# A change to a kernel

A Trainium2 kernel in Tile for eight cores. Each change is traced through the code before it is run; then its result is given, and at the end why.

## The inputs

From the reference program:

~~~python
kernel_name = 'mk_seq_preln_d1_jaxref_r8_404764'
~~~

The reference program's inputs, by name, type and shape, before any split over the cores:

~~~text
L0_attn_hidden_states: bfloat16 [2, 2048, 128]
L0_attn_rel_pos: bfloat16 [1]
L0_attn_Wq: bfloat16 [128, 128]
L0_attn_Wk: bfloat16 [128, 128]
L0_attn_Wv: bfloat16 [128, 128]
L0_attn_Wo: bfloat16 [128, 128]
L0_ffn_Wg: bfloat16 [128, 8]
L0_ffn_W1: bfloat16 [8, 128, 256]
L0_ffn_W2: bfloat16 [8, 256, 128]
~~~

## The kernel

This version passes the check below.

~~~python
import numpy as np
import ml_dtypes
import concourse.bass as bass
from concourse import mybir
from concourse.masks import make_identity
N_HEADS = 8
SEG = 512
NT = 4
EPS = 1e-5
A = mybir.AluOpType
F = mybir.ActivationFunctionType
AX = mybir.AxisListType
BF = mybir.dt.bfloat16
FP = mybir.dt.float32
def input_shard_spec():
    return {"L0_attn_hidden_states": ("core_a", ("core_b", "hbm"), None)}
def _tables():
    gamma = 1.0 - np.exp2(-5.0 - np.arange(N_HEADS, dtype=np.float64))
    i = np.arange(64)
    diff = i[None, :] - i[:, None]
    amask = np.zeros((2, 64, 4, 64))
    for g in range(4):
        for par in range(2):
            amask[par, :, g, :] = np.where(diff >= 0, 0.25 * gamma[2 * g + par] ** np.maximum(diff, 0), 0.0)
    gh = np.repeat(gamma, 16)
    t = np.arange(SEG)
    kdec = gh[None, None, :] ** (-(128 * np.arange(NT)[None, :, None] + np.arange(128)[:, None, None] + 1.0))
    qdec = 0.25 * gh[:, None] ** (t[None, :] + 1.0)
    par_row = (np.arange(128) // 16) % 2
    smask = (par_row[:, None] == (np.arange(32) // 16)[None, :]).astype(np.float64)
    head = np.arange(128) // 16
    bmask = (head[:, None] == head[None, :]).astype(np.float64)
    kt_ = np.concatenate([kdec.reshape(128, -1), smask], axis=1)
    qt_ = np.concatenate([qdec, amask.reshape(128, -1), bmask], axis=1)
    coef = np.zeros((8, 128, 8, 128))
    for p in range(8):
        for r in range(8):
            if r // 4 == p // 4 and r < p:
                coef[p, np.arange(128), r, np.arange(128)] = gh ** (SEG * (p - r))
    return [a.astype(ml_dtypes.bfloat16) for a in (kt_, qt_, coef.reshape(8, 128, 1024))]
def kernel(tc, ins, outs):
    nc = tc.nc
    E = mybir.EngineType
    with tc.sbuf_pool(name="sb", bufs=1) as sb, tc.psum_pool(name="ps", bufs=2) as ps, tc.manual_schedule(
            engines={E.PE, E.DVE, E.Activation, E.Pool, E.SP}):
        allst = sb.tile([128, 8, 32], BF, name="allst")
        ev = [sb.tile([128, 8, 256], BF, name=f"ev{h}") for h in range(2)]
        with tc.collective(replica_groups=[list(range(8))], shared_outs=[allst[:], ev[0][:], ev[1][:]], sems=3) as cc:
            _body(tc, nc, ins, outs[0], sb, ps, cc, allst, ev)
def _body(tc, nc, ins, out, sb, ps, cc, allst, ev):
    x = ins["L0_attn_hidden_states"]
    kt_np, qt_np, ct_np = _tables()
    ktab = nc.inline_tensor(kt_np)
    qtab = nc.inline_tensor(qt_np)
    ctab = nc.inline_tensor(ct_np)
    V, S, G, T = nc.vector, nc.scalar, nc.gpsimd, nc.tensor
    if True:
        def bank(tag, dt=FP):
            return ps.tile([128, 512], dt, name="bank" + tag, tag=tag, bufs=4 if tag == "A" else 2)
        xb = sb.tile([128, NT, 128], BF, name="xb")
        nc.sync.dma_start(out=xb[:], in_=x[0].rearrange("(n p) d -> p n d", p=128))
        wr = sb.tile([128, 3, 128], BF, name="wr")
        nc.sync.dma_start(out=wr[:, 0, :], in_=ins["L0_attn_Wk"][:, :])
        nc.sync.dma_start(out=wr[:, 1, :], in_=ins["L0_attn_Wv"][:, :])
        kta = sb.tile([128, 544], BF, name="kta")
        nc.sync.dma_start(out=kta[:], in_=ktab[:, :])
        kdec = kta[:, 0:512]
        smask = kta[:, 512:544]
        nc.sync.dma_start(out=wr[:, 2, :], in_=ins["L0_attn_Wq"][:, :])
        qta = sb.tile([128, 896], BF, name="qta")
        nc.sync.dma_start(out=qta[:], in_=qtab[:, :])
        qdec = qta[:, 0:512]
        amask = qta[:, 512:768].rearrange("p (g c) -> p g c", g=4)
        bmask = qta[:, 768:896]
        wo = sb.tile([128, 128], BF, name="wo")
        nc.sync.dma_start(out=wo[:], in_=ins["L0_attn_Wo"][:, :])
        pid = nc.sync.partition_id()
        diag = sb.tile([128, 8, 128], BF, name="diag")
        nc.sync.dma_start(out=diag[:].rearrange("p r m -> p (r m)"),
                          in_=ctab[bass.ds(pid, 1), :, :].rearrange("o p r -> p (o r)"))
        wg = sb.tile([128, 8], BF, name="wg")
        nc.sync.dma_start(out=wg[:], in_=ins["L0_ffn_Wg"][:, :])
        w1 = sb.tile([128, 8, 128, 2], BF, name="w1")
        w2 = sb.tile([128, 8, 2, 128], BF, name="w2")
        w1f = w1[:].rearrange("p e q k -> p e (q k)")
        w2f = w2[:].rearrange("p e k d -> p e (k d)")
        w1d = ins["L0_ffn_W1"].rearrange("e d h -> d e h")
        w2d = ins["L0_ffn_W2"].rearrange("e (p k) d -> p e (k d)", k=2)
        def load(dst, src, q):
            nc.sync.dma_start(out=dst[:, 2 * q:2 * q + 2, :], in_=src[:, 2 * q:2 * q + 2, :])
        for q in range(4):
            load(w1f, w1d, q)
            load(w2f, w2d, q)
        S.preload_act_table_set("natural_log_exp_and_others")
        idb = sb.tile([128, 128], BF, name="idb")
        make_identity(nc, idb[:])
        ones = sb.tile([128, 1], BF, name="ones")
        G.memset(ones[:], 1.0 / 128)
        epsc = sb.tile([128, 1], FP, name="epsc")
        G.memset(epsc[:], EPS)
        vd = sb.tile([128, 8, 128], BF, name="vd")
        V.memset(vd[:], 0.0)
        cmat = sb.tile([128, 128], BF, name="cmat")
        V.tensor_scalar(cmat[:], idb[:], -1.0 / 128, None, op0=A.add)
        st = sb.tile([128, NT, 6], FP, name="st")
        mv = sb.tile([128, NT, 2], FP, name="mv")
        lnv = sb.tile([128, NT], FP, name="lnv")
        rs1 = sb.tile([128, NT], FP, name="rs1")
        xn = sb.tile([128, NT, 128], BF, name="xn")
        xr = sb.tile([128, 512], BF, name="xr")
        xt = sb.tile([128, 512], BF, name="xt")
        xrp = bank("B", BF)
        for n in range(NT):
            T.transpose(xrp[:, n * 128:(n + 1) * 128], xb[:, n, :], idb[:])
        for h in range(2):
            hs = slice(2 * h, 2 * h + 2)
            for n in (2 * h, 2 * h + 1):
                V.bn_stats(st[:, n, :], xb[:, n, :])
            for n in (2 * h, 2 * h + 1):
                V.bn_aggr(mv[:, n, :], st[:, n, :])
            S.activation(lnv[:, hs], mv[:, hs, 1], F.Ln, bias=epsc[:])
            S.activation(rs1[:, hs], lnv[:, hs], F.Exp, scale=-0.5)
        for h in range(2):
            b = bank("A", BF)
            for k in range(2):
                n = 2 * h + k
                V.tensor_scalar(xn[:, n, :], xb[:, n, :], mv[:, n, 0:1], rs1[:, n:n + 1], op0=A.subtract, op1=A.mult)
                T.transpose(b[:, k * 128:(k + 1) * 128], xn[:, n, :], idb[:])
            S.copy(xt[:, 256 * h:256 * h + 256], b[:, 0:256])
        pmask = sb.tile([128, 2], FP, name="pmask")
        G.tensor_copy(pmask[:], smask[:, 0:32:16])
        kd = sb.tile([128, NT, 128], BF, name="kd")
        vn = sb.tile([128, NT, 128], BF, name="vn")
        kb = bank("C")
        vb = bank("C")
        for n in range(NT):
            ns = slice(n * 128, n * 128 + 128)
            T.matmul(kb[:, ns], xt[:, ns], wr[:, 0, :], start=True, stop=True)
            T.matmul(vb[:, ns], xt[:, ns], wr[:, 1, :], start=True, stop=True)
        V.tensor_tensor(kd[:].rearrange("p n d -> p (n d)"), kb[:], kdec, op=A.mult)
        S.copy(vn[:].rearrange("p n d -> p (n d)"), vb[:])
        ktb = bank("A")
        T.matmul(ktb[:], wr[:, 0, :], xt[:], start=True, stop=True)
        kt2 = sb.tile([128, 8, 2, 64], BF, name="kt2")
        S.activation(kt2[:, :, 0, :], ktb[:].rearrange("p (c j) -> p c j", c=8), F.Copy, scale=pmask[:, 0:1])
        V.tensor_scalar(kt2[:, :, 1, :], ktb[:].rearrange("p (c j) -> p c j", c=8), pmask[:, 1:2], None, op0=A.mult)
        cgs = [slice(32 * g, 32 * g + 32) for g in range(4)]
        qtb = bank("A")
        s4 = bank("A")
        for n in range(NT):
            for g in range(4):
                T.matmul(s4[cgs[g], 0:32], kd[:, n, cgs[g]], vn[:, n, cgs[g]], start=(n == 0), stop=(n == NT - 1),
                         tile_position=(0, 32 * g))
        lst = sb.tile([128, 32], BF, name="lst")
        V.tensor_tensor(lst[:], s4[:, 0:32], smask, op=A.mult)
        inc0 = cc.remote_dma_broadcast_einops(allst[:], lst[:], remote_sem=cc.sems[0], repeat="R p f -> S p R f")
        cc.wait_inc(cc.sems[0], inc0, acquire=[allst[:]])
        T.matmul(qtb[:], wr[:, 2, :], xt[:], start=True, stop=True)
        q = sb.tile([128, 512], BF, name="q")
        S.copy(q[:], qtb[:])
        qd = sb.tile([128, 512], BF, name="qd")
        G.tensor_tensor(qd[:], q[:], qdec, op=A.mult)
        vdb = bank("B")
        for c in range(8):
            for par in range(2):
                T.matmul(vdb[64 * par:64 * par + 64, c * 64:c * 64 + 64], xt[:, c * 64:c * 64 + 64],
                         wr[:, 1, :].rearrange("p (g r e) -> p g r e", g=4, r=2)[:, :, par, :], start=True, stop=True,
                         tile_position=(0, 64 * par))
        for par in range(2):
            rows = slice(64 * par, 64 * par + 64)
            S.copy(vd[rows].rearrange("p c (g r e) -> p (c g) r e", g=4, r=2)[:, :, par, :],
                   vdb[rows, :].rearrange("p (c e) -> p c e", e=16))
        ab = [bank("A") for _ in range(4)]
        att = sb.tile([128, 4, 8, 64], BF, name="att")
        for g in range(4):
            for c in range(8):
                T.matmul(ab[g][:, c * 64:c * 64 + 64], kt2[cgs[g], c, :, :].rearrange("p a j -> p (a j)"),
                         q[cgs[g], c * 64:c * 64 + 64], start=True, stop=True, tile_position=(32 * g, 0))
        tb = bank("C")
        hb_ = bank("C")
        for n in range(3):
            T.matmul(tb[:, n * 128:n * 128 + 128], kd[:, n, :], vn[:, n, :], start=True, stop=True)
        for n in range(NT):
            T.matmul(hb_[:, n * 128:n * 128 + 128], kd[0:64, n, :], vn[0:64, n, :], start=True, stop=True)
        def mask_att(g):
            m = amask[:, g, :].unsqueeze(1).to_broadcast([128, 8, 64])
            if g == 3:
                raw = sb.tile([128, 8, 64], BF, name="raw")
                S.copy(raw[:].rearrange("p c i -> p (c i)"), ab[g][:])
                G.tensor_tensor(att[:, g], raw[:], m, op=A.mult)
            else:
                V.tensor_tensor(att[:, g], ab[g][:].rearrange("p (c i) -> p c i", c=8), m, op=A.mult)
        mask_att(0)
        mask_att(1)
        mask_att(3)
        mask_att(2)
        ssb = sb.tile([128, 7, 128], BF, name="ssb")
        V.tensor_tensor(ssb[:, 0:3, :], tb[:, 0:384].rearrange("p (m c) -> p m c", m=3),
                        bmask.unsqueeze(1).to_broadcast([128, 3, 128]), op=A.mult)
        V.tensor_tensor(ssb[:, 3:7, :], hb_[:].rearrange("p (m c) -> p m c", m=4),
                        bmask.unsqueeze(1).to_broadcast([128, 4, 128]), op=A.mult)
        S.copy(xr[:], xrp[:, 0:512])
        ob = bank("B")
        for g in range(4):
            for c in range(8):
                T.matmul(ob[cgs[g], c * 64:c * 64 + 64], vd[:, c, cgs[g]], att[:, g, c, :], start=(c == 0), stop=False,
                         tile_position=(0, 32 * g))
        for n in range(3):
            T.matmul(ob[:, 128 * n + 128:512], ssb[:, n, :], qd[:, 128 * n + 128:512], start=False, stop=False)
        for n in range(NT):
            hs = slice(n * 128 + 64, n * 128 + 128)
            T.matmul(ob[:, hs], ssb[:, 3 + n, :], qd[:, hs], start=False, stop=False)
        sip = bank("B")
        for r in range(8):
            T.matmul(sip[:, 0:32], diag[:, r, :], allst[:, r, :], start=(r == 0), stop=(r == 7))
        sin = sb.tile([128, 4, 32], BF, name="sin")
        V.tensor_tensor(sin[:], sip[:, 0:32].unsqueeze(1).to_broadcast([128, 4, 32]),
                        bmask.rearrange("p (g c) -> p g c", g=4), op=A.mult)
        T.matmul(ob[:], sin[:].rearrange("p g c -> p (g c)"), qd[:], start=False, stop=True)
        o = sb.tile([128, 512], BF, name="o")
        S.copy(o[:, 0:256], ob[:, 0:256])
        V.tensor_copy(o[:, 256:512], ob[:, 256:512])
        wsum = sb.tile([128, 1], FP, name="wsum")
        V.tensor_reduce(wsum[:], wo[:], axis=AX.X, op=A.add)
        wob = sb.tile([128, 1], BF, name="wob")
        V.tensor_scalar(wob[:], wsum[:], -1.0 / 128, None, op0=A.mult)
        x2b = sb.tile([128, 2, 256], BF, name="x2b")
        x2l = sb.tile([128, 2, 256], BF, name="x2l")
        x2q = sb.tile([128, 2, 256], BF, name="x2q")
        for h in range(2):
            hs = slice(256 * h, 256 * h + 256)
            b = bank("A")
            T.matmul(b[:, 0:256], cmat[:], xr[:, hs], start=True, stop=False)
            T.matmul(b[:, 0:256], wo[:], o[:, hs], start=False, stop=False)
            T.matmul(b[:, 0:256], wob[:, 0:1].to_broadcast([128, 128]), o[:, hs], start=False, stop=True)
            S.copy(x2b[:, h, :], b[:, 0:256])
            V.scalar_tensor_tensor(x2l[:, h, :], b[:, 0:256], 1.0, x2b[:, h, :], op0=A.mult, op1=A.subtract)
            G.tensor_tensor(x2q[:, h, :], x2b[:, h, :], x2b[:, h, :], op=A.mult)
        ops = [bank("C"), bank("C")]
        cw = sb.tile([128, 2, 8, 2], FP, name="cw")
        def gate():
            gb = bank("B")
            for n in range(NT):
                h, k = n // 2, n % 2
                c = slice(k * 128, k * 128 + 128)
                T.matmul(gb[:, n * 8:n * 8 + 8], x2b[:, h, c], wg[:], start=True, stop=False)
                T.matmul(gb[:, n * 8:n * 8 + 8], x2l[:, h, c], wg[:], start=False, stop=True)
            for n in range(NT):
                h, k = n // 2, n % 2
                c = slice(k * 128, k * 128 + 128)
                T.matmul(gb[:, 32 + n:33 + n], x2q[:, h, c], ones[:], start=True, stop=True)
            t4 = [128, NT]
            t48 = [128, NT, 8]
            def tl(shape, name):
                return sb.tile(shape, FP, name=name)
            l2, g2, r22 = [tl(t4, "g" + str(i)) for i in range(3)]
            S.activation(l2[:], gb[:, 32:36], F.Ln, bias=epsc[:])
            S.activation(g2[:], l2[:], F.Exp, scale=-0.5)
            S.activation(r22[:], l2[:], F.Exp, scale=-1.0)
            z, mx, zs, ex, sel, pm = [tl(t48, "h" + str(i)) for i in range(6)]
            V.tensor_tensor(z[:], gb[:, 0:32].rearrange("p (n e) -> p n e", e=8),
                            g2[:].unsqueeze(2).to_broadcast(t48), op=A.mult)
            for n in range(NT):
                V.max(mx[:, n, :], z[:, n, :])
            V.tensor_tensor(zs[:], z[:], mx[:, :, 0:1].to_broadcast(t48), op=A.subtract)
            S.activation(ex[:], zs[:], F.Exp)
            V.tensor_tensor(sel[:], z[:], mx[:, :, 1:2].to_broadcast(t48), op=A.is_ge)
            V.tensor_tensor(pm[:], ex[:], sel[:], op=A.mult)
            ssum, tsum, den, rd, rr = [tl(t4, "i" + str(i)) for i in range(5)]
            V.tensor_reduce(ssum[:], ex[:], axis=AX.X, op=A.add)
            V.tensor_reduce(tsum[:], pm[:], axis=AX.X, op=A.add)
            V.scalar_tensor_tensor(den[:], ssum[:], 1e-8, tsum[:], op0=A.mult, op1=A.add)
            V.reciprocal(rd[:], den[:])
            V.tensor_tensor(rr[:], rd[:], r22[:], op=A.mult)
            V.tensor_tensor(cw[:].rearrange("p h e k -> p h k e"),
                            pm[:].rearrange("p (h k) e -> p h k e", h=2),
                            rr[:].rearrange("p (h k) -> p h k", h=2).unsqueeze(3).to_broadcast([128, 2, 2, 8]), op=A.mult)
        steps = [(h, e) for h in range(2) for e in range(8)]
        rsq = {}
        ybs = {}
        ycs = {}
        def s_w1(s):
            h, e = steps[s]
            hb = bank("A")
            for k in range(2):
                T.matmul(hb[:, k * 256:k * 256 + 256], w1[:, e, :, k], x2b[:, h, :], start=True, stop=True)
            r = sb.tile([128, 512], BF, name="r", tag="r", bufs=4)
            S.activation(r[:], hb[:], F.Relu)
            rsq[s] = r
        def s_sq(s):
            r2 = sb.tile([128, 512], BF, name="r2", tag="r2", bufs=4)
            eng = G if s % 16 in POOL_SQ else V
            eng.tensor_tensor(r2[:], rsq[s][:], rsq[s][:], op=A.mult)
            rsq[s] = r2
        def s_w2(s):
            h, e = steps[s]
            if e % 2 == 0:
                ybs[s // 2] = bank("B")
            yb = ybs[s // 2]
            for k in range(2):
                c0 = ((e % 2) * 2 + k) * 128
                for hh in range(2):
                    T.matmul(yb[:, c0:c0 + 128], rsq[s][:, hh * 256 + k * 128:hh * 256 + k * 128 + 128], w2[:, e, hh, :],
                             start=(hh == 0), stop=(hh == 1))
            if e % 2 == 1:
                yc = sb.tile([128, 4, 128], BF, name="yc", tag="yc", bufs=2)
                V.tensor_tensor(yc[:], yb[:].rearrange("p (a d) -> p a d", a=4),
                                cw[:, h, e - 1:e + 1, :].rearrange("p e k -> p (e k)").unsqueeze(2).to_broadcast([128, 4, 128]), op=A.mult)
                ycs[s // 2] = yc
        def s_sum(p):
            h, ep = p // 4, p % 4
            for de in range(2):
                T.matmul(ops[h][:, 0:256], idb[:], ycs[p][:, 2 * de:2 * de + 2, :].rearrange("p a d -> p (a d)"),
                         start=False, stop=(ep == 3 and de == 1))
        def s_attn(h):
            for k in range(2):
                n = 2 * h + k
                T.matmul(ops[h][:, k * 128:k * 128 + 128], o[:, n * 128:n * 128 + 128], wo[:], start=(k == 0), stop=False)
        def s_fin(h):
            fin = sb.tile([128, 2, 128], BF, name=f"fin{h}")
            V.tensor_tensor(fin[:], ops[h][:, 0:256].rearrange("p (k d) -> p k d", k=2), xb[:, 2 * h:2 * h + 2, :], op=A.add)
            inc = cc.remote_dma_broadcast_einops(ev[h][:], fin[:].rearrange("p a d -> p (a d)"), remote_sem=cc.sems[1 + h],
                                                 repeat="R p f -> S p R f")
            cc.wait_inc(cc.sems[1 + h], inc, acquire=[ev[h][:]])
            od = out.rearrange("b (s h n p) d -> h b s p n d", s=4, h=2, n=2, p=128)
            for b in range(2):
                for s in range(4):
                    nc.sync.dma_start(out=od[h, b, s], in_=ev[h][:, b * 4 + s, :].rearrange("p (n d) -> p n d", n=2))
        POOL_SQ = (0, 1, 4, 7, 10, 12)
        L1, L2, L3 = 1, 3, 5
        for t in range(16 + L3 + 1):
            if t < 16:
                s_w1(t)
            if t == 1:
                gate()
                s_attn(0)
                s_attn(1)
            if 0 <= t - L1 < 16:
                s_sq(t - L1)
            if 0 <= t - L2 < 16:
                s_w2(t - L2)
            if 0 <= t - L3 < 16 and (t - L3) % 2 == 1:
                s_sum((t - L3) // 2)
                if (t - L3) % 8 == 7:
                    s_fin((t - L3) // 8)
~~~

## The check

Each version is built for the chip and then run in the instruction-level simulator with its race detector on. The run must end, and the outputs must be finite and agree with the reference within bounds. A version can fail by a data race, a semaphore race, a deadlock, NaN or inf, wrong values, a read of memory that it has not written, or a refusal by the build. The simulator fills memory that was never written with NaN and refuses most reads of bytes that still belong to an earlier tile. Tile gives a tile its slot at its first write; tiles of one tag take their slots in the order in which the code first writes them, while other ready work may be reordered; a deadlock over slots is found when the kernel is built.

## Change 1, to the kernel above

~~~diff
--- before.py
+++ after.py
@@ -28,10 +28,8 @@
     qdec = 0.25 * gh[:, None] ** (t[None, :] + 1.0)
     par_row = (np.arange(128) // 16) % 2
     smask = (par_row[:, None] == (np.arange(32) // 16)[None, :]).astype(np.float64)
-    head = np.arange(128) // 16
-    bmask = (head[:, None] == head[None, :]).astype(np.float64)
     kt_ = np.concatenate([kdec.reshape(128, -1), smask], axis=1)
-    qt_ = np.concatenate([qdec, amask.reshape(128, -1), bmask], axis=1)
+    qt_ = np.concatenate([qdec, amask.reshape(128, -1)], axis=1)
     coef = np.zeros((8, 128, 8, 128))
     for p in range(8):
         for r in range(8):
@@ -67,30 +65,27 @@
         kdec = kta[:, 0:512]
         smask = kta[:, 512:544]
         nc.sync.dma_start(out=wr[:, 2, :], in_=ins["L0_attn_Wq"][:, :])
-        qta = sb.tile([128, 896], BF, name="qta")
+        qta = sb.tile([128, 768], BF, name="qta")
         nc.sync.dma_start(out=qta[:], in_=qtab[:, :])
         qdec = qta[:, 0:512]
         amask = qta[:, 512:768].rearrange("p (g c) -> p g c", g=4)
-        bmask = qta[:, 768:896]
         wo = sb.tile([128, 128], BF, name="wo")
         nc.sync.dma_start(out=wo[:], in_=ins["L0_attn_Wo"][:, :])
+        w1 = sb.tile([128, 8, 128, 2], BF, name="w1")
+        w2 = sb.tile([128, 8, 2, 128], BF, name="w2")
+        nc.sync.dma_start(out=w1[:].rearrange("p e q k -> p e (q k)"), in_=ins["L0_ffn_W1"].rearrange("e d h -> d e h"))
+        w2f = w2[:].rearrange("p e k d -> p e (k d)")
+        w2d = ins["L0_ffn_W2"].rearrange("e (p k) d -> p e (k d)", k=2)
+        for z in range(2):
+            nc.sync.dma_start(out=w2f[:, 4 * z:4 * z + 4, :], in_=w2d[:, 4 * z:4 * z + 4, :])
+        wg = sb.tile([128, 8], BF, name="wg")
+        nc.sync.dma_start(out=wg[:], in_=ins["L0_ffn_Wg"][:, :])
         pid = nc.sync.partition_id()
         diag = sb.tile([128, 8, 128], BF, name="diag")
         nc.sync.dma_start(out=diag[:].rearrange("p r m -> p (r m)"),
                           in_=ctab[bass.ds(pid, 1), :, :].rearrange("o p r -> p (o r)"))
-        wg = sb.tile([128, 8], BF, name="wg")
-        nc.sync.dma_start(out=wg[:], in_=ins["L0_ffn_Wg"][:, :])
-        w1 = sb.tile([128, 8, 128, 2], BF, name="w1")
-        w2 = sb.tile([128, 8, 2, 128], BF, name="w2")
-        w1f = w1[:].rearrange("p e q k -> p e (q k)")
-        w2f = w2[:].rearrange("p e k d -> p e (k d)")
-        w1d = ins["L0_ffn_W1"].rearrange("e d h -> d e h")
-        w2d = ins["L0_ffn_W2"].rearrange("e (p k) d -> p e (k d)", k=2)
-        def load(dst, src, q):
-            nc.sync.dma_start(out=dst[:, 2 * q:2 * q + 2, :], in_=src[:, 2 * q:2 * q + 2, :])
-        for q in range(4):
-            load(w1f, w1d, q)
-            load(w2f, w2d, q)
+        xp = sb.tile([128, 2, 256], BF, name="xp")
+        nc.sync.dma_start(out=xp[:], in_=x[0].rearrange("(h p k) d -> p h (k d)", h=2, k=2))
         S.preload_act_table_set("natural_log_exp_and_others")
         idb = sb.tile([128, 128], BF, name="idb")
         make_identity(nc, idb[:])
@@ -100,18 +95,22 @@
         G.memset(epsc[:], EPS)
         vd = sb.tile([128, 8, 128], BF, name="vd")
         V.memset(vd[:], 0.0)
-        cmat = sb.tile([128, 128], BF, name="cmat")
-        V.tensor_scalar(cmat[:], idb[:], -1.0 / 128, None, op0=A.add)
+        wke = sb.tile([128, 2, 128], BF, name="wke")
+        G.memset(wke[:], 0.0)
+        wbk = bank("B")
+        def warm(n, cols=512):
+            for _ in range(n):
+                T.matmul(wbk[:, 0:cols], vd[:, 0, :], vd[:].rearrange("p c e -> p (c e)")[:, 0:cols], start=True, stop=True)
+        warm(9)
         st = sb.tile([128, NT, 6], FP, name="st")
         mv = sb.tile([128, NT, 2], FP, name="mv")
         lnv = sb.tile([128, NT], FP, name="lnv")
         rs1 = sb.tile([128, NT], FP, name="rs1")
         xn = sb.tile([128, NT, 128], BF, name="xn")
-        xr = sb.tile([128, 512], BF, name="xr")
         xt = sb.tile([128, 512], BF, name="xt")
-        xrp = bank("B", BF)
-        for n in range(NT):
-            T.transpose(xrp[:, n * 128:(n + 1) * 128], xb[:, n, :], idb[:])
+        for par in range(2):
+            G.tensor_copy(wke[:, par, :].rearrange("p (g r e) -> p g r e", g=4, r=2)[:, :, par, :],
+                          wr[:, 0, :].rearrange("p (g r e) -> p g r e", g=4, r=2)[:, :, par, :])
         for h in range(2):
             hs = slice(2 * h, 2 * h + 2)
             for n in (2 * h, 2 * h + 1):
@@ -127,8 +126,16 @@
                 V.tensor_scalar(xn[:, n, :], xb[:, n, :], mv[:, n, 0:1], rs1[:, n:n + 1], op0=A.subtract, op1=A.mult)
                 T.transpose(b[:, k * 128:(k + 1) * 128], xn[:, n, :], idb[:])
             S.copy(xt[:, 256 * h:256 * h + 256], b[:, 0:256])
-        pmask = sb.tile([128, 2], FP, name="pmask")
-        G.tensor_copy(pmask[:], smask[:, 0:32:16])
+        nm = sb.tile([128, NT], FP, name="nm")
+        nmh = sb.tile([128, NT], BF, name="nmh")
+        nml = sb.tile([128, NT], BF, name="nml")
+        G.tensor_scalar(nm[:], mv[:, :, 0], -1.0, None, op0=A.mult)
+        G.tensor_copy(nmh[:], nm[:])
+        G.tensor_tensor(nml[:], nm[:], nmh[:], op=A.subtract)
+        wsum = sb.tile([128, 1], FP, name="wsum")
+        V.tensor_reduce(wsum[:], wo[:], axis=AX.X, op=A.add)
+        wob = sb.tile([128, 1], BF, name="wob")
+        V.tensor_scalar(wob[:], wsum[:], -1.0 / 128, None, op0=A.mult)
         kd = sb.tile([128, NT, 128], BF, name="kd")
         vn = sb.tile([128, NT, 128], BF, name="vn")
         kb = bank("C")
@@ -139,13 +146,18 @@
             T.matmul(vb[:, ns], xt[:, ns], wr[:, 1, :], start=True, stop=True)
         V.tensor_tensor(kd[:].rearrange("p n d -> p (n d)"), kb[:], kdec, op=A.mult)
         S.copy(vn[:].rearrange("p n d -> p (n d)"), vb[:])
-        ktb = bank("A")
-        T.matmul(ktb[:], wr[:, 0, :], xt[:], start=True, stop=True)
         kt2 = sb.tile([128, 8, 2, 64], BF, name="kt2")
-        S.activation(kt2[:, :, 0, :], ktb[:].rearrange("p (c j) -> p c j", c=8), F.Copy, scale=pmask[:, 0:1])
-        V.tensor_scalar(kt2[:, :, 1, :], ktb[:].rearrange("p (c j) -> p c j", c=8), pmask[:, 1:2], None, op0=A.mult)
+        ktb = []
+        for par in range(2):
+            ktb.append(bank("A"))
+            T.matmul(ktb[par][:], wke[:, par, :], xt[:], start=True, stop=True)
+        V.tensor_copy(kt2[:, :, 1, :], ktb[1][:].rearrange("p (c j) -> p c j", c=8))
+        S.copy(kt2[:, :, 0, :], ktb[0][:].rearrange("p (c j) -> p c j", c=8))
         cgs = [slice(32 * g, 32 * g + 32) for g in range(4)]
         qtb = bank("A")
+        T.matmul(qtb[:], wr[:, 2, :], xt[:], start=True, stop=True)
+        q = sb.tile([128, 512], BF, name="q")
+        S.copy(q[:], qtb[:])
         s4 = bank("A")
         for n in range(NT):
             for g in range(4):
@@ -155,126 +167,120 @@
         V.tensor_tensor(lst[:], s4[:, 0:32], smask, op=A.mult)
         inc0 = cc.remote_dma_broadcast_einops(allst[:], lst[:], remote_sem=cc.sems[0], repeat="R p f -> S p R f")
         cc.wait_inc(cc.sems[0], inc0, acquire=[allst[:]])
-        T.matmul(qtb[:], wr[:, 2, :], xt[:], start=True, stop=True)
-        q = sb.tile([128, 512], BF, name="q")
-        S.copy(q[:], qtb[:])
+        for par in range(2):
+            for cp in range(2):
+                rows = slice(64 * par, 64 * par + 64)
+                src = slice(64 * cp, 64 * cp + 64)
+                G.tensor_copy(vd[rows].rearrange("p (n c) (g r e) -> p n c g r e", c=2, g=4, r=2)[:, :, cp, :, par, :],
+                              vn[src].rearrange("p n (g r e) -> p n g r e", g=4, r=2)[:, :, :, par, :])
         qd = sb.tile([128, 512], BF, name="qd")
         G.tensor_tensor(qd[:], q[:], qdec, op=A.mult)
-        vdb = bank("B")
-        for c in range(8):
-            for par in range(2):
-                T.matmul(vdb[64 * par:64 * par + 64, c * 64:c * 64 + 64], xt[:, c * 64:c * 64 + 64],
-                         wr[:, 1, :].rearrange("p (g r e) -> p g r e", g=4, r=2)[:, :, par, :], start=True, stop=True,
-                         tile_position=(0, 64 * par))
-        for par in range(2):
-            rows = slice(64 * par, 64 * par + 64)
-            S.copy(vd[rows].rearrange("p c (g r e) -> p (c g) r e", g=4, r=2)[:, :, par, :],
-                   vdb[rows, :].rearrange("p (c e) -> p c e", e=16))
+        tb = bank("C")
+        for n in range(3):
+            for g in range(4):
+                T.matmul(tb[cgs[g], n * 32:n * 32 + 32], kd[:, n, cgs[g]], vn[:, n, cgs[g]], start=True, stop=True,
+                         tile_position=(0, 32 * g))
+        for n in range(NT):
+            for g in range(4):
+                T.matmul(tb[cgs[g], 96 + n * 32:128 + n * 32], kd[0:64, n, cgs[g]], vn[0:64, n, cgs[g]], start=True,
+                         stop=True, tile_position=(0, 32 * g))
+        ssb = sb.tile([128, 7, 32], BF, name="ssb")
+        V.tensor_tensor(ssb[:], tb[:, 0:224].rearrange("p (m c) -> p m c", m=7),
+                        smask.unsqueeze(1).to_broadcast([128, 7, 32]), op=A.mult)
         ab = [bank("A") for _ in range(4)]
         att = sb.tile([128, 4, 8, 64], BF, name="att")
         for g in range(4):
             for c in range(8):
                 T.matmul(ab[g][:, c * 64:c * 64 + 64], kt2[cgs[g], c, :, :].rearrange("p a j -> p (a j)"),
                          q[cgs[g], c * 64:c * 64 + 64], start=True, stop=True, tile_position=(32 * g, 0))
-        tb = bank("C")
-        hb_ = bank("C")
-        for n in range(3):
-            T.matmul(tb[:, n * 128:n * 128 + 128], kd[:, n, :], vn[:, n, :], start=True, stop=True)
-        for n in range(NT):
-            T.matmul(hb_[:, n * 128:n * 128 + 128], kd[0:64, n, :], vn[0:64, n, :], start=True, stop=True)
-        def mask_att(g):
-            m = amask[:, g, :].unsqueeze(1).to_broadcast([128, 8, 64])
-            if g == 3:
-                raw = sb.tile([128, 8, 64], BF, name="raw")
-                S.copy(raw[:].rearrange("p c i -> p (c i)"), ab[g][:])
-                G.tensor_tensor(att[:, g], raw[:], m, op=A.mult)
-            else:
-                V.tensor_tensor(att[:, g], ab[g][:].rearrange("p (c i) -> p c i", c=8), m, op=A.mult)
-        mask_att(0)
-        mask_att(1)
-        mask_att(3)
-        mask_att(2)
-        ssb = sb.tile([128, 7, 128], BF, name="ssb")
-        V.tensor_tensor(ssb[:, 0:3, :], tb[:, 0:384].rearrange("p (m c) -> p m c", m=3),
-                        bmask.unsqueeze(1).to_broadcast([128, 3, 128]), op=A.mult)
-        V.tensor_tensor(ssb[:, 3:7, :], hb_[:].rearrange("p (m c) -> p m c", m=4),
-                        bmask.unsqueeze(1).to_broadcast([128, 4, 128]), op=A.mult)
-        S.copy(xr[:], xrp[:, 0:512])
+        raw = sb.tile([128, 2, 8, 64], BF, name="raw")
+        am = [amask[:, g, :].unsqueeze(1).to_broadcast([128, 8, 64]) for g in range(4)]
+        for g in range(2):
+            V.tensor_tensor(att[:, g], ab[g][:].rearrange("p (c i) -> p c i", c=8), am[g], op=A.mult)
+            S.copy(raw[:, g].rearrange("p c i -> p (c i)"), ab[2 + g][:])
+        for g in range(2, 4):
+            V.tensor_tensor(att[:, g], raw[:, g - 2], am[g], op=A.mult)
+        x2p = [bank("A"), bank("A")]
+        for n in range(NT):
+            dst = x2p[n // 2][:, (n % 2) * 128:(n % 2) * 128 + 128]
+            T.matmul(dst, xb[:, n, :], idb[:], start=(n % 2 == 0), stop=False)
+            T.matmul(dst, nmh[:, n:n + 1].to_broadcast([128, 128]), idb[:], start=False, stop=False)
+            T.matmul(dst, nml[:, n:n + 1].to_broadcast([128, 128]), idb[:], start=False, stop=False)
         ob = bank("B")
         for g in range(4):
             for c in range(8):
                 T.matmul(ob[cgs[g], c * 64:c * 64 + 64], vd[:, c, cgs[g]], att[:, g, c, :], start=(c == 0), stop=False,
                          tile_position=(0, 32 * g))
+        def inter(w, lo, hi, last=False):
+            for g in range(4):
+                T.matmul(ob[cgs[g], lo:hi], w[cgs[g], :], qd[cgs[g], lo:hi], start=False, stop=last,
+                         tile_position=(32 * g, 32 * g))
         for n in range(3):
-            T.matmul(ob[:, 128 * n + 128:512], ssb[:, n, :], qd[:, 128 * n + 128:512], start=False, stop=False)
-        for n in range(NT):
-            hs = slice(n * 128 + 64, n * 128 + 128)
-            T.matmul(ob[:, hs], ssb[:, 3 + n, :], qd[:, hs], start=False, stop=False)
+            inter(ssb[:, n, :], 128 * n + 128, 512)
+        for n in range(NT):
+            inter(ssb[:, 3 + n, :], n * 128 + 64, n * 128 + 128)
         sip = bank("B")
         for r in range(8):
             T.matmul(sip[:, 0:32], diag[:, r, :], allst[:, r, :], start=(r == 0), stop=(r == 7))
-        sin = sb.tile([128, 4, 32], BF, name="sin")
-        V.tensor_tensor(sin[:], sip[:, 0:32].unsqueeze(1).to_broadcast([128, 4, 32]),
-                        bmask.rearrange("p (g c) -> p g c", g=4), op=A.mult)
-        T.matmul(ob[:], sin[:].rearrange("p g c -> p (g c)"), qd[:], start=False, stop=True)
+        sin = sb.tile([128, 32], BF, name="sin")
+        V.tensor_copy(sin[:], sip[:, 0:32])
+        inter(sin[:], 0, 512, True)
         o = sb.tile([128, 512], BF, name="o")
         S.copy(o[:, 0:256], ob[:, 0:256])
-        V.tensor_copy(o[:, 256:512], ob[:, 256:512])
-        wsum = sb.tile([128, 1], FP, name="wsum")
-        V.tensor_reduce(wsum[:], wo[:], axis=AX.X, op=A.add)
-        wob = sb.tile([128, 1], BF, name="wob")
-        V.tensor_scalar(wob[:], wsum[:], -1.0 / 128, None, op0=A.mult)
+        S.copy(o[:, 256:512], ob[:, 256:512])
         x2b = sb.tile([128, 2, 256], BF, name="x2b")
         x2l = sb.tile([128, 2, 256], BF, name="x2l")
         x2q = sb.tile([128, 2, 256], BF, name="x2q")
         for h in range(2):
             hs = slice(256 * h, 256 * h + 256)
-            b = bank("A")
-            T.matmul(b[:, 0:256], cmat[:], xr[:, hs], start=True, stop=False)
+            b = x2p[h]
             T.matmul(b[:, 0:256], wo[:], o[:, hs], start=False, stop=False)
             T.matmul(b[:, 0:256], wob[:, 0:1].to_broadcast([128, 128]), o[:, hs], start=False, stop=True)
             S.copy(x2b[:, h, :], b[:, 0:256])
+            V.tensor_tensor(x2q[:, h, :], x2b[:, h, :], x2b[:, h, :], op=A.mult)
             V.scalar_tensor_tensor(x2l[:, h, :], b[:, 0:256], 1.0, x2b[:, h, :], op0=A.mult, op1=A.subtract)
-            G.tensor_tensor(x2q[:, h, :], x2b[:, h, :], x2b[:, h, :], op=A.mult)
         ops = [bank("C"), bank("C")]
         cw = sb.tile([128, 2, 8, 2], FP, name="cw")
+        t4 = [128, NT]
+        t48 = [128, NT, 8]
+        def tl(shape, name):
+            return sb.tile(shape, FP, name=name)
+        l2, g2, r22 = [tl(t4, "g" + str(i)) for i in range(3)]
+        zc, zs, mx, ex, sel, pm = [tl(t48, "h" + str(i)) for i in range(6)]
+        ssum, tsum, den, rd, rr = [tl(t4, "i" + str(i)) for i in range(5)]
         def gate():
             gb = bank("B")
             for n in range(NT):
                 h, k = n // 2, n % 2
-                c = slice(k * 128, k * 128 + 128)
-                T.matmul(gb[:, n * 8:n * 8 + 8], x2b[:, h, c], wg[:], start=True, stop=False)
-                T.matmul(gb[:, n * 8:n * 8 + 8], x2l[:, h, c], wg[:], start=False, stop=True)
+                T.matmul(gb[:, 32 + n:33 + n], x2q[:, h, k:256:2], ones[:], start=True, stop=True)
             for n in range(NT):
                 h, k = n // 2, n % 2
-                c = slice(k * 128, k * 128 + 128)
-                T.matmul(gb[:, 32 + n:33 + n], x2q[:, h, c], ones[:], start=True, stop=True)
-            t4 = [128, NT]
-            t48 = [128, NT, 8]
-            def tl(shape, name):
-                return sb.tile(shape, FP, name=name)
-            l2, g2, r22 = [tl(t4, "g" + str(i)) for i in range(3)]
+                T.matmul(gb[:, n * 8:n * 8 + 8], x2b[:, h, k:256:2], wg[:], start=True, stop=False)
+                T.matmul(gb[:, n * 8:n * 8 + 8], x2l[:, h, k:256:2], wg[:], start=False, stop=True)
+            lg = gb[:, 0:32].rearrange("p (n e) -> p n e", e=8)
             S.activation(l2[:], gb[:, 32:36], F.Ln, bias=epsc[:])
             S.activation(g2[:], l2[:], F.Exp, scale=-0.5)
             S.activation(r22[:], l2[:], F.Exp, scale=-1.0)
-            z, mx, zs, ex, sel, pm = [tl(t48, "h" + str(i)) for i in range(6)]
-            V.tensor_tensor(z[:], gb[:, 0:32].rearrange("p (n e) -> p n e", e=8),
-                            g2[:].unsqueeze(2).to_broadcast(t48), op=A.mult)
             for n in range(NT):
-                V.max(mx[:, n, :], z[:, n, :])
-            V.tensor_tensor(zs[:], z[:], mx[:, :, 0:1].to_broadcast(t48), op=A.subtract)
+                V.max(mx[:, n, :], lg[:, n, :])
+            V.tensor_tensor(zc[:], lg, mx[:, :, 0:1].to_broadcast(t48), op=A.subtract)
+            V.tensor_tensor(sel[:], lg, mx[:, :, 1:2].to_broadcast(t48), op=A.is_ge)
+            V.tensor_tensor(zs[:], zc[:], g2[:].unsqueeze(2).to_broadcast(t48), op=A.mult)
+            yield
             S.activation(ex[:], zs[:], F.Exp)
-            V.tensor_tensor(sel[:], z[:], mx[:, :, 1:2].to_broadcast(t48), op=A.is_ge)
+            yield
+            V.tensor_reduce(ssum[:], ex[:], axis=AX.X, op=A.add)
             V.tensor_tensor(pm[:], ex[:], sel[:], op=A.mult)
-            ssum, tsum, den, rd, rr = [tl(t4, "i" + str(i)) for i in range(5)]
-            V.tensor_reduce(ssum[:], ex[:], axis=AX.X, op=A.add)
             V.tensor_reduce(tsum[:], pm[:], axis=AX.X, op=A.add)
+            yield
             V.scalar_tensor_tensor(den[:], ssum[:], 1e-8, tsum[:], op0=A.mult, op1=A.add)
             V.reciprocal(rd[:], den[:])
             V.tensor_tensor(rr[:], rd[:], r22[:], op=A.mult)
+            yield
             V.tensor_tensor(cw[:].rearrange("p h e k -> p h k e"),
                             pm[:].rearrange("p (h k) e -> p h k e", h=2),
                             rr[:].rearrange("p (h k) -> p h k", h=2).unsqueeze(3).to_broadcast([128, 2, 2, 8]), op=A.mult)
+            yield
         steps = [(h, e) for h in range(2) for e in range(8)]
         rsq = {}
         ybs = {}
@@ -300,8 +306,11 @@
             for k in range(2):
                 c0 = ((e % 2) * 2 + k) * 128
                 for hh in range(2):
-                    T.matmul(yb[:, c0:c0 + 128], rsq[s][:, hh * 256 + k * 128:hh * 256 + k * 128 + 128], w2[:, e, hh, :],
+                    T.matmul(yb[:, c0:c0 + 128], rsq[s][:, hh * 256 + k:hh * 256 + 256:2], w2[:, e, hh, :],
                              start=(hh == 0), stop=(hh == 1))
+        def s_yc(s):
+            h, e = steps[s]
+            yb = ybs[s // 2]
             if e % 2 == 1:
                 yc = sb.tile([128, 4, 128], BF, name="yc", tag="yc", bufs=2)
                 V.tensor_tensor(yc[:], yb[:].rearrange("p (a d) -> p a d", a=4),
@@ -315,30 +324,36 @@
         def s_attn(h):
             for k in range(2):
                 n = 2 * h + k
-                T.matmul(ops[h][:, k * 128:k * 128 + 128], o[:, n * 128:n * 128 + 128], wo[:], start=(k == 0), stop=False)
+                T.matmul(ops[h][:, k * 128:k * 128 + 128], o[:, h * 256 + k:h * 256 + 256:2], wo[:], start=(k == 0), stop=False)
         def s_fin(h):
-            fin = sb.tile([128, 2, 128], BF, name=f"fin{h}")
-            V.tensor_tensor(fin[:], ops[h][:, 0:256].rearrange("p (k d) -> p k d", k=2), xb[:, 2 * h:2 * h + 2, :], op=A.add)
-            inc = cc.remote_dma_broadcast_einops(ev[h][:], fin[:].rearrange("p a d -> p (a d)"), remote_sem=cc.sems[1 + h],
+            fin = sb.tile([128, 256], BF, name=f"fin{h}")
+            V.tensor_tensor(fin[:], ops[h][:, 0:256], xp[:, h, :], op=A.add)
+            inc = cc.remote_dma_broadcast_einops(ev[h][:], fin[:], remote_sem=cc.sems[1 + h],
                                                  repeat="R p f -> S p R f")
             cc.wait_inc(cc.sems[1 + h], inc, acquire=[ev[h][:]])
-            od = out.rearrange("b (s h n p) d -> h b s p n d", s=4, h=2, n=2, p=128)
-            for b in range(2):
-                for s in range(4):
-                    nc.sync.dma_start(out=od[h, b, s], in_=ev[h][:, b * 4 + s, :].rearrange("p (n d) -> p n d", n=2))
-        POOL_SQ = (0, 1, 4, 7, 10, 12)
-        L1, L2, L3 = 1, 3, 5
+            od = out.rearrange("b (s h p k) d -> h p (b s) (k d)", s=4, h=2, k=2)
+            for z in range(2):
+                nc.sync.dma_start(out=od[h, :, 4 * z:4 * z + 4, :], in_=ev[h][:, 4 * z:4 * z + 4, :])
+        POOL_SQ = (0, 3, 6, 9, 12)
+        gt = gate()
+        L1, L2, L3 = 1, 3, 6
         for t in range(16 + L3 + 1):
             if t < 16:
                 s_w1(t)
             if t == 1:
-                gate()
+                next(gt)
                 s_attn(0)
                 s_attn(1)
             if 0 <= t - L1 < 16:
                 s_sq(t - L1)
+            if 2 <= t <= 4:
+                next(gt)
+            if t == 4:
+                next(gt)
             if 0 <= t - L2 < 16:
                 s_w2(t - L2)
+            if 0 <= t - L2 - 1 < 16:
+                s_yc(t - L2 - 1)
             if 0 <= t - L3 < 16 and (t - L3) % 2 == 1:
                 s_sum((t - L3) // 2)
                 if (t - L3) % 8 == 7:
~~~

### Trace

1. The hunks in the diff's order.
 - `_tables`: `bmask` goes; `qt_` is 512+256 = 768 columns.
 - Loads: `qta` is [128,768]; `w1` is loaded by one DMA and `w2` by two; `wg` and `diag` move; `xp` is new.
 - Setup: `cmat`, `xr`, `xrp` go; `wke`, `wbk` (tag B) and `warm(9)` arrive.
 - Statistics: `pmask` goes; `nm`, `nmh`, `nml` are new; `wsum`/`wob` move up.
 - Keys: two `ktb` banks (tag A); the `qtb` matmul and `q` copy move before `s4`.
 - `vd` is filled by Pool copies from `vn`; `vdb` goes.
 - `tb` holds 224 columns, `ssb` is [128,7,32]; `hb_` goes.
 - Masks go through `raw`; `x2p` takes two A banks.
 - `inter` writes `ob` at `tile_position=(32*g, 32*g)`; `sin` is [128,32].
 - `gate` is a generator; `s_yc` is split off; L3 = 6; tokens pair as 2p+k; output takes two DMAs per half.

2. Removed names. `bmask`, `cmat`, `xr`, `xrp`, `pmask`, `vdb`, `hb_` have no remaining reader: `ssb` now uses `smask`, `sin` is a plain copy, x2 starts from `x2p`. `amask` is `qta[:, 512:768]`, the last 256 columns of the 768, so the shapes agree.

3. Tag B, two slots. The order of first writes is `wbk`, `ob`, `sip`, `gb`, then `yb0`... `wbk` is written by nine zero matmuls and never read, so it frees when those finish. `ob` takes the other slot and `sip` reuses that of `wbk`. `gb` waits on `ob` (two S copies to `o`) or `sip` (V copy to `sin`), both issued earlier and on the path to x2. `warm` reads `vd` columns 0..511 after `V.memset(vd[:], 0.0)`; the later Pool overwrite is a WAR dependence that Tile tracks.

4. Tag A, four slots. Order: b0, b1, ktb0, ktb1, qtb, s4, ab0..3, x2p0, x2p1, hb. `qtb` needs the first `xt` copy, `s4` the second. `ab0..3` need `kt2`'s two copies, `q`'s copy and `lst`, all issued before. `x2p0` and `x2p1` need two of the four slots back; V's `att[:,0]` and `att[:,1]` free two, and those need only `ab0` and `ab1`, earlier on the PE queue. `hb0` and `hb1` need the S copies into `raw`; `hb2` needs V's `x2l` for half 0. No wait points forward.

5. Tag C: kb, vb, tb, ops0, ops1. `tb` needs V's `kd`; `ops` need `vn`'s copy and V's `ssb`. All are behind them.

6. Is x2 still centred? `xb[:, n, :]` against the identity gives x transposed; the broadcast `nmh` and `nml` give minus the mean per token column, split into high and low bf16. For n=0 start is true and clears the whole bank over all four quadrants. n=1 has start false, but its columns 128..255 have clear bits, so its first matmul overwrites and the next two add, as the Trainium skill states for PSUM flags. `wo` and `wob` then add to 0:256. The result matches the old `cmat` form.

7. `kt2`: `wke[:, par]` holds only columns with r == par, the rest zero from the Pool memset. Rows of the other parity therefore come out zero in `ktb[par]`, what `pmask` did.

8. `vd`: chunk c = 2n+cp, token j is row 64cp+j of `vn[:, n]`. Destination rows are 64par+j, `[64,4,4,16]` on both sides. Head columns of the other parity remain zero. For par=0, cp=1 the copy moves partitions 64..127 to 0..63 on Pool. Is a partition shift legal there? Both patterns have a one-row dim 0 and the starts are 0 and 64. The Trainium skill describes cores as owning 16 partitions each and does not say that a Pool copy's output start must equal its input start; this stays a small risk. Neither operand is in PSUM.

9. `tb`: for each quadrant, seven disjoint 32-column matmuls, each start and stop. A later start clears bits, not data, and nothing accumulates. The K=64 group starts at row 0, column 32g, matching its operands. The mask `smask` of [128,32] keeps same-head blocks, since p//16 parity against j//16 is exact inside a 32-row group.

10. `inter`: four different row tiles write one bank, `ob`. Could they collide? The GPSIMD-free part of the question is PE against PE: the PSUM page of the Trainium skill reports the measured collision for different row tiles in one bank × quadrant. Here row tile 32g writes only `ob[cgs[g], ...]`, quadrant g, so no two of these tiles meet in a quadrant. That page also quotes vendor guidance forbidding different row tiles in one bank at once, more strictly. The earlier `att` matmuls are K=128 over the same quadrants, another tiling mode than the K=32 of `inter`. The suspicion is not fully shut, but the diagonal positions answer the measured rule.

11. `ob` values: `start=(c == 0)` per quadrant clears it, other columns overwrite, then `inter` adds with start false. `sin` needs no mask: `lst` was multiplied by `smask` and `diag` only scales rows.

12. Gate: yields follow `zs`, `ex`, `tsum`, `rr`, `cw`: five. `next(gt)` runs at t=1,2,3,4 and 4: five, so no StopIteration. `cw` is issued at t=4, before `s_yc(1)` at t=5. g2 is positive, so comparing unscaled `lg` preserves the selection. Each vector op takes at most one PSUM tensor.

13. Pipeline slots. `yb0` is written at t=3,4 and read at 5; `yb1` at 5,6, read at 7; `yb2` first at 7, needing only t=5's read. `yc2` at t=9 needs `s_sum(0)` at t=7. The last trip t=21 gives p=7 and `s_fin(1)`; t=13 gives `s_fin(0)`. r2 from t=s+1 is consumed at s+3 within four buffers.

14. Token order: `k:256:2` has 128 entries for k=0 and 1, used alike in gate, `s_w2` and `s_attn`. `xp` row p is tokens 2p and 2p+1, and `od` is `h p (b s) (k d)`. With s=4 of 512 tokens, b's stride is 4 times s's, so the merge is regular. Slices are [128,4,256] on both sides, replacing index b*4+s.

15. Collectives: the three semaphores and their increments keep one use each; `lst` depends on no Pool work behind the wait.

16. Weighing: no fault was reached. The riskiest new access is `inter`'s row tiles sharing the `ob` bank, answered by `ob[cgs[g], lo:hi]` with `tile_position=(32 * g, 32 * g)`; next is the shifted Pool copy. The forecast is a pass.

Verdict before the run: it passes the check (chance of passing: 77 in 100).

### Result

The version passed the check.

## Why change 1 passed

A near version read memory that it had not written, or went out of bounds:

~~~text
concourse.bass_interp.WorkerFailure: Worker process crashed during simulation: 1 (exit code 1), 2 (exit code 1), 3 (exit code 1), 4 (exit code 1), 5 (exit code 1), 6 (exit code 1), 7 (exit code 1), 8 (exit code 1)
Worker 1 raised RuntimeError: Attempt to read data for sbuf tensor cw_437 (id: 49) accessed memory that's uninitialized
(The other workers' errors are in this exception's `raised`, and on stderr.)
~~~

From that version to this one:

~~~diff
--- before.py
+++ after.py
@@ -309,4 +309,7 @@
                     T.matmul(yb[:, c0:c0 + 128], rsq[s][:, hh * 256 + k:hh * 256 + 256:2], w2[:, e, hh, :],
                              start=(hh == 0), stop=(hh == 1))
+        def s_yc(s):
+            h, e = steps[s]
+            yb = ybs[s // 2]
             if e % 2 == 1:
                 yc = sb.tile([128, 4, 128], BF, name="yc", tag="yc", bufs=2)
@@ -334,5 +337,5 @@
         POOL_SQ = (0, 3, 6, 9, 12)
         gt = gate()
-        L1, L2, L3 = 1, 3, 5
+        L1, L2, L3 = 1, 3, 6
         for t in range(16 + L3 + 1):
             if t < 16:
@@ -344,8 +347,12 @@
             if 0 <= t - L1 < 16:
                 s_sq(t - L1)
-            if 2 <= t <= 5:
+            if 2 <= t <= 4:
+                next(gt)
+            if t == 4:
                 next(gt)
             if 0 <= t - L2 < 16:
                 s_w2(t - L2)
+            if 0 <= t - L2 - 1 < 16:
+                s_yc(t - L2 - 1)
             if 0 <= t - L3 < 16 and (t - L3) % 2 == 1:
                 s_sum((t - L3) // 2)
~~~

The easiest place to break is `cw`. The generator `gate` writes it only in its fifth segment, after the yield that follows `rr`, and the yc multiply reads it. The rule comes from the code and the message: Tile tracks dependencies in the order the code issues instructions, so a read issued before its only writer has no producer, and the simulator refuses most reads of never-written bytes, this one included.

In the near version the multiply still sat in `s_w2`, and `next(gt)` ran at t=1 and then under `if 2 <= t <= 5:`, so at t=1, 2, 3, 4, 5. `s_w2(1)` runs at t = 1 + L2 = 4, with four segments issued, so `cw` was unwritten. That fits "sbuf tensor cw_437 ... accessed memory that's uninitialized"; the message names the tensor, not the reader, but the yc multiply is the only instruction in the code that reads `cw`.

In the passing version the extra `if t == 4:` issues the fifth segment at t=4, ahead of `s_w2`. `s_yc(t - L2 - 1)` puts the first multiply at t=5. By the code's order either alone would suffice; each alone is not run. `L3 = 6` moves the first `s_sum` to t=7, after that multiply; with 5 it would come at t=6, still after (not run).

The trace in hindsight. Step 12 decided it: five yields, five `next(gt)` calls, and `cw` issued at t=4 before `s_yc(1)` at t=5.

One step is false. Step 13 says "The last trip t=21": `range(16 + L3 + 1)` is range(23), so the last trip is t=22, which issues nothing. The rest of that step recounts correctly: t=21 does give p=7 and `s_fin(1)`.

Step 8 left the legality of the shifted Pool copy open; the build and simulator accepted it. Step 10 left row tiles sharing the `ob` bank partly open; the run shows only that the checker accepts it, and the chip is not run. The closing step ranked these two above `cw`, the place where the near version failed.

To carry over. When a block is split into a generator advanced inside a software-pipelined loop, count the `next` calls issued before the first read of each tile the generator writes, including those earlier in the same trip. Also find which stage function holds that read and at what lag it first runs.
